# A change to a kernel

A Trainium2 kernel in raw Bass. Each change is traced through the code before it is run; then its result is given, and at the end why.

## The inputs

From the reference program:

~~~python
kernel_name = 'mk_adaln_ffn_d4_seqx_r4_2518c5'
~~~

The reference program's inputs, by name, type and shape:

~~~text
x: float32 [4, 512, 512]
fside_BxSxS_0: float32 [4, 512, 512]
cond_512: float32 [4, 128]
L0_cond_w: float32 [512]
L0_cond_u: float32 [512]
L0_ffn_w1: float32 [2048, 512]
L0_ffn_b1: float32 [2048]
L0_ffn_ln_g: float32 [2048]
L0_ffn_ln_b: float32 [2048]
L0_ffn_w2: float32 [512, 2048]
L0_ffn_b2: float32 [512]
L1_cond_w: float32 [512]
L1_cond_u: float32 [512]
L1_ffn_w_up: float32 [1024, 512]
L1_ffn_w_down: float32 [512, 1024]
L2_cond_w: float32 [512]
L2_cond_u: float32 [512]
L2_ffn_W_gate: float32 [8, 512]
L2_ffn_w_gate_proj: float32 [8, 512, 256]
L2_ffn_w_up_proj: float32 [8, 512, 256]
L2_ffn_w_down_proj: float32 [8, 256, 512]
L3_cond_w: float32 [512]
L3_cond_u: float32 [512]
L3_ffn_SU_ug: float32 [512]
L3_ffn_SU_dp: float32 [2048]
L3_ffn_Wscale_ug: float32 [4096]
L3_ffn_Wscale_dp: float32 [512]
L3_ffn_W_up: float32 [2048, 512]
L3_ffn_W_gate: float32 [2048, 512]
L3_ffn_W_down: float32 [512, 2048]
~~~

## The kernel

This version passes the check below. Parts that the changes do not touch are left out, as marked.

~~~python
from contextlib import ExitStack
import concourse.bass as bass
from concourse import mybir
F32 = mybir.dt.float32
F32R = mybir.dt.float32r
BF16 = mybir.dt.bfloat16
F16 = mybir.dt.float16
U32 = mybir.dt.uint32
ALU = mybir.AluOpType
ACT = mybir.ActivationFunctionType
AXIS = mybir.AxisListType
ds = bass.ds
P = 128
LAYERS = 4
BATCH, TIME, CH = 4, 512, 512
TOK = BATCH * TIME
CT = CH // P
TILES = TOK // P
TPB = TIME // P
UNITS = CT * BATCH
FF0, FF1, FF3 = 2048, 1024, 2048
# ... lines 22 to 33 left out
ROUTE_COLS = sum(width for _, width in ROUTE_CONSTANTS)
EPS = 1e-5
# ... lines 36 to 46 left out
    def at(self, i):
        return self.sem, self.start + (i + 1) * self.step
def due(j, lag, n, every=1):
    i, left = divmod(j - lag, every)
    return range(i, i + 1) if left == 0 and 0 <= i < n else ()
# ... lines 52 to 79 left out
class Tables:
# ... lines 81 to 105 left out
    def set_constants(self, eng):
# ... lines 107 to 111 left out
        eng.memset(c["minus_half"][:, :], -0.5)
# ... lines 113 to 170 left out
class Ternary:
# ... lines 172 to 179 left out
    def round(self, eng, i):
        raw, inv = self.raw[i % self.slots], self.c["wscale_inv"]
# ... lines 182 to 188 left out
    def __init__(self, core, scope, c, d, out, layer, slots, gate=None, preloads=(), banks=(),
                 first=0, count=UNITS, tiles=None, added=()):
        self.preloads, self.layer, self.c, self.banks = preloads, layer, c, banks
        self.core, self.slots, self.gate, self.count = core, slots, gate, count
# ... lines 193 to 206 left out
    def E(self, name):
        return self.e.setdefault(name, self.core.event(self.tag + name))
# ... lines 209 to 393 left out
        eng.activation(r0, fd, ACT.Ln, bias=self.c["tiny"][:, :]).then_inc(*self.E("ln").inc)
# ... lines 395 to 400 left out
        eng.activation(r0, r0, ACT.Exp, scale=-1.0).then_inc(*self.E("recip").inc)
# ... lines 402 to 427 left out
def front(core, c, d, z_out, down_mid):
# ... lines 429 to 431 left out
    E = lambda n: e.setdefault(n, core.event(f"front_{n}"))
# ... lines 433 to 436 left out
    with ExitStack() as s:
# ... lines 438 to 442 left out
        junk = core.sb(s, "front_junk", [P, CT * FF0 // 4], BF16)
        pieces = [d["w12"][:, 1, k:k + PIECE] for k in range(0, CT * FF0, PIECE)]
        pieces += [d["wud"][:, t, k:k + PIECE] for t in range(2) for k in range(0, CT * FF1, PIECE)]
        N1, N2, NU = CT, CT * FF0 // PIECE, CT * FF1 // PIECE
# ... lines 447 to 453 left out
        half = CT * FF0 // 4
# ... lines 455 to 488 left out
        def _(eng):
            def total(n):
# ... lines 491 to 494 left out
                else:
                    eng.wait_ge(*E("scales").at(0))
# ... lines 497 to 540 left out
        def _(eng):
# ... lines 542 to 550 left out
            def scale(n):
                eng.wait_ge(*E("total").at(n))
                for at, size in ((((0, 1), P * CT * FF0),), (((1, 2), P * CT * FF0), ((2, 4), P * CT * FF1)))[n]:
                    at = slice(*at)
                    last = eng.tensor_scalar(c["wscales"][:, at], p_sum[:, at], 1.0 / size, EPS, ALU.mult, ALU.max)
                last.then_inc(*E("scales").inc)
                eng.wait_ge(*E("scales").at(n))
                at = slice(0, 1) if n == 0 else slice(1, 4)
                eng.reciprocal(c["wscale_inv"][:, at], c["wscales"][:, at]).then_inc(*E("inverse").inc)
# ... lines 560 to 585 left out
def layer0(core, c, d, z_in, wkv_out, tern):
    nc = core.nc
    e = {}
    def E(name):
        return e.setdefault(name, core.event(f"l0_{name}"))
    FT = FF0 // P
# ... lines 592 to 594 left out
    with ExitStack() as s:
# ... lines 596 to 599 left out
        a, n, qt2 = pair("a", FF0), pair("n", FF0), pair("qt2_", FF0, BF16)
        ident16, ident16_ready = core.sb(s, "l0_ident16", [P, P], F16), E("ident16")
        y = pair("y", CH)
        diag = [core.sb(s, "l0_diag", [P, P], F32)] * 2
        junk = core.sb(s, "l0_junk", [P, CH], BF16)
        ss1, m1, rr1, mr1, iv1, c1, dq1 = (col(x) for x in ("ss1", "m1", "rr1", "mr1", "iv1", "c1", "dq1"))
        rdq1 = col("rdq1")
        mean, ss2, rstd, ss3, m3 = (col(x) for x in ("mean", "ss2", "rstd", "ss3", "m3"))
        rr3, mr3, iv3, c3, dq3 = (col(x) for x in ("rr3", "mr3", "iv3", "c3", "dq3"))
        rows = {k: core.sb(s, f"l0_row_{k}", [P, w], F32) for k, w in (("b1", FF0), ("g", FF0), ("b", FF0), ("b2", CH))}
        p_z = p_t = core.banks(s, "l0_pz", [P, CH])
        p_a = core.banks(s, "l0_pa", [P, FF0])
# ... lines 612 to 643 left out
        def _(eng):
# ... lines 645 to 653 left out
                eng.wait_ge(*E("qm1").at(i))
                for k in range(CT):
                    last = eng.matmul(p_t[:, k * P:(k + 1) * P], low_half(qm1[p], k), ident16[:, :], start=True, stop=True)
                last.then_inc(*E("cols_of_q1").inc)
            def bias(i, p):
                if i == 0:
                    eng.wait_ge(*bias_in.at(0))
                eng.wait_ge(*E("diag").at(i))
                if i >= 1:
                    eng.wait_ge(*E("silu").at(i - 1))
                if i >= 3:
                    eng.wait_ge(*E("qt2").at(i - 3))
                for m in range(FF0 // 512):
                    eng.matmul(p_a[:, m * 512:(m + 1) * 512], diag[p][:, :], rows["b1"][:, m * 512:(m + 1) * 512],
                               start=True, stop=False)
            def up(i, p):
                eng.wait_ge(*E("qt1").at(i))
                for m in range(FF0 // 512):
                    for k in range(CT):
                        last = eng.matmul(p_a[:, m * 512:(m + 1) * 512], qt1[p][:, k * P:(k + 1) * P],
                                          w1[:, k * FF0 + m * 512:k * FF0 + (m + 1) * 512],
                                          start=False, stop=(k == CT - 1))
                last.then_inc(*E("up").inc)
            def cols_of_q2(i, p):
                eng.wait_ge(*E("qm2").at(i))
                eng.wait_ge(*E("silu").at(up_to_last(i + 2)))
                for k in range(FT):
                    last = eng.matmul(p_a[:, k * P:(k + 1) * P], low_half(n[p], k), ident16[:, :], start=True, stop=True)
                last.then_inc(*E("cols_of_q2").inc)
            def down(i, p):
                eng.wait_ge(*E("qt2").at(i))
                if i >= 1:
                    eng.wait_ge(*E("x").at(i - 1))
                eng.wait_ge(*tern.signed.at(W2_PARTS - 1))
                for k in range(FT):
                    last = eng.matmul(p_y[:, :], qt2[p][:, k * P:(k + 1) * P], w2[:, k * CH:(k + 1) * CH],
                                      start=(k == 0), stop=(k == FT - 1))
                last.then_inc(*E("down").inc)
            def cols_of_y(i, p):
                eng.wait_ge(*E("y").at(i))
                for k in range(CT):
                    last = eng.transpose(p_x[:, k * P:(k + 1) * P], y[p][:, k * P:(k + 1) * P], c["ident"][:, :])
                last.then_inc(*E("cols_of_y").inc)
            for j in range(TILES + 4):
                for i in due(j, 1, TILES):
                    w.den_on_tensor(eng, i, i % w.slots)
                for i in due(j, 1, TILES):
                    bias(i, i % 2)
                for i in due(j, 0, TILES):
                    rows_of_z(i, i % 2)
                for i in due(j, 1, TILES):
                    up(i, i % 2)
                for i in due(j, 4, TILES):
                    down(i, i % 2)
                for i in due(j, 1, TILES):
                    w.num_on_tensor(eng, i, i % w.slots)
                for i in due(j, 3, TILES):
                    cols_of_q2(i, i % 2)
                for i in due(j, 4, TILES):
                    cols_of_y(i, i % 2)
                for i in due(j, 0, TILES):
                    cols_of_q1(i, i % 2)
        @block.scalar
        def _(eng):
            def squares1(i, p):
                eng.wait_ge(*E("rows_of_z").at(i))
                if i >= 1:
                    eng.wait_ge(*E("ss1").at(i - 1))
                if i >= 2:
                    eng.wait_ge(*E("rr1_v").at(i - 2))
                eng.activation(junk[:, :], p_z[:, :], ACT.Square, accum_out=ss1[p][:, :]).then_inc(*E("ss1").inc)
            def q1_cols(i, p):
                eng.wait_ge(*E("cols_of_q1").at(i))
                if i >= 2:
                    eng.wait_ge(*E("up").at(i - 2))
                eng.activation(qt1[p][:, :], p_t[:, :], ACT.Identity, bias=c["neg_of_half"][:, :]).then_inc(*E("qt1").inc)
            def diagonal(i, p):
                eng.wait_ge(*E("rdq1").at(i))
                if i >= 1:
                    eng.wait_ge(*E("up").at(i - 1))
# ... lines 734 to 739 stand in the diff
                eng.activation(a[p][:, :], p_a[:, :], ACT.Silu, scale=dq1[p][:, :]).then_inc(*E("silu").inc)
            def gelu(i, p):
                eng.wait_ge(*E("silu").at(i))
                if i >= 2:
                    eng.wait_ge(*E("mean").at(i - 2))
                eng.activation(a[p][:, :], a[p][:, :], ACT.Gelu, accum_out=mean[p][:, :]).then_inc(*E("gelu").inc)
            def squares2(i, p):
                eng.wait_ge(*E("mean").at(i))
                if i >= 2:
                    eng.wait_ge(*E("rstd_v").at(i - 2))
                    eng.wait_ge(*E("cols_of_q2").at(i - 2))
                eng.activation(n[p][:, :], a[p][:, :], ACT.Square, bias=mean[p][:, :], accum_out=ss2[p][:, :]).then_inc(*E("ss2").inc)
            def squares3(i, p):
                eng.wait_ge(*E("n").at(i))
                if i >= 2:
                    eng.wait_ge(*E("rr3_v").at(i - 2))
                eng.activation(a[p][:, :], n[p][:, :], ACT.Square, accum_out=ss3[p][:, :]).then_inc(*E("ss3").inc)
            def q2_cols(i, p):
                eng.wait_ge(*E("cols_of_q2").at(i))
                if i >= 2:
                    eng.wait_ge(*E("down").at(i - 2))
                eng.activation(qt2[p][:, :], p_a[:, :], ACT.Identity, bias=c["neg_of_half"][:, :]).then_inc(*E("qt2").inc)
            eng.preload_act_table_set(EXP_LN_TABLES)
            for j in range(TILES + 3):
                for i in due(j, 1, TILES):
                    w.recip_ln(eng, i, i % w.slots)
                for i in due(j, 3, TILES):
                    squares3(i, i % 2)
                for i in due(j, 0, TILES):
                    squares1(i, i % 2)
                for i in due(j, 0, TILES):
                    w.exps(eng, i, i % w.slots)
                for i in due(j, 1, TILES):
                    w.recip_exp(eng, i, i % w.slots)
                for i in due(j, 1, TILES):
                    silu(i, i % 2)
                for i in due(j, 1, TILES):
                    gelu(i, i % 2)
                for i in due(j, 0, TILES):
                    diagonal(i, i % 2)
                for i in due(j, 1, TILES):
                    w.take_num(eng, i, i % w.slots)
                for i in due(j, 3, TILES):
                    q2_cols(i, i % 2)
                for i in due(j, 1, TILES):
                    squares2(i, i % 2)
                for i in due(j, 0, TILES):
                    q1_cols(i, i % 2)
                for k in (2 * j, 2 * j + 1):
                    if k < len(tern.parts):
# ... lines 790 to 857 stand in the diff
                    eng.wait_ge(*rows_in.at(2))
                if i >= 2:
                    eng.wait_ge(*E("cols_of_q2").at(i - 2))
                eng.scalar_tensor_tensor(n[p][:, :], a[p][:, :], mean[p][:, :], rows["g"][:, :], ALU.add, ALU.mult).then_inc(*E("t").inc)
                eng.wait_ge(*E("t").at(i))
                eng.scalar_tensor_tensor(n[p][:, :], n[p][:, :], rstd[p][:, :], rows["b"][:, :], ALU.mult, ALU.add).then_inc(*E("n").inc)
            def max3(i, p):
                eng.wait_ge(*E("n").at(i))
# ... lines 866 to 881 stand in the diff
            def residual(i, p):
                eng.wait_ge(*E("cols_of_y").at(i))
                eng.tensor_tensor(x_tile(i), x_tile(i), t3(p_x[:, :]), ALU.add).then_inc(*E("x").inc)
            eng.tensor_copy(ident16[:, :], c["ident"][:, :]).then_inc(*ident16_ready.inc)
            for j in range(TILES + 4):
                for i in due(j, 0, TILES):
# ... lines 888 to 899 stand in the diff
                    scales3(i, i % 2)
                for i in due(j, 0, TILES):
                    scales1(i, i % 2)
                for i in due(j, 3, TILES):
# ... lines 904 to 918 stand in the diff
                for i in due(j, 1, TILES):
# ... lines 920 to 927 stand in the diff
def layer1(core, c, d, ratio, wkv_out, down_mid, down_full, load_up):
    nc = core.nc
    e = {}
    def E(name):
        return e.setdefault(name, core.event(f"l1_{name}"))
    OT = FF1 // P
    r_in = core.dma_event("l1_ratio_loaded")
    with ExitStack() as s:
        pair = lambda n, w, dt=F32: core.pair(s, f"l1_{n}_", [P, w], dt)
        col = lambda n: core.pair(s, f"l1_{n}_", [P, 1], F32)
        rt, gate = pair("rt", CH), pair("gate", CH)
        z = gate
        qm1, qt1 = pair("qm1_", CH), pair("qt1_", CH, BF16)
        h, sums, hh, hl = pair("h", FF1), pair("sums", FF1), pair("hh", FF1, F32R), pair("hl", FF1, F32R)
        ident16, ident16_ready = core.sb(s, "l1_ident16", [P, P], F16), E("ident16")
        qm2, qt2, y = pair("qm2_", FF1), pair("qt2_", FF1, BF16), pair("y", CH)
        m1, c1, dq1, ds1 = (col(x) for x in ("m1", "c1", "dq1", "ds1"))
        m2, iv2, c2, dq2 = (col(x) for x in ("m2", "iv2", "c2", "dq2"))
        p_z = p_t = core.banks(s, "l1_pz", [P, CH])
        p_u = core.banks(s, "l1_pu", [P, FF1])
        p_g = core.banks(s, "l1_pg", [P, FF1])
        p_y = p_x = core.banks(s, "l1_py", [P, CH])
        p_h = core.banks(s, "l1_ph", [P, CH])
        x_tile = lambda i: c["x"][:, :, ds(i * P, P)]
        t3 = lambda ap: ap.rearrange("p (k t) -> p k t", t=P)
        H = core.sb(s, "H_layer1", [P, 1, CT, CT, P], F32R)
        hadamard_row = lambda k: H[:, 0, k, :, :].rearrange("p b q -> p (b q)")
        H_built, H_last = core.event("l1_hadamard"), 6
        wu, wd = c["wut"], c["wdt"]
        H16, h16_in = core.sb(s, "H16", [P, P], F32), core.event("h16_loaded", 16)
        every16 = lambda t: t.rearrange("(m s) n -> m (s n)", s=FF3 // P)
        dt = WholeTransform(core, s, lambda i: every16(down_mid)[:, ds(i * CH, CH)],
                            lambda i: every16(down_full)[:, ds(i * CH, CH)], H16, p_h, "down_second")
        w = Wkv(core, s, c, d, wkv_out, 2, 2, preloads=("recip",), added=("both", "later", "num"),
                banks=[core.banks(s, "l1_wkv", [P, TIME])])
        block = s.enter_context(nc.Block())
        @block.sync
        def _(eng):
            eng.dma_start(H16[:, :], d["had_tiles"]).then_inc(*h16_in.inc)
            def load(i, p):
                if i >= 2:
                    eng.wait_ge(*E("z").at(i - 2))
                eng.dma_start(t3(rt[p][:, :]), ratio.rearrange("p (k t) -> p k t", k=CT)[:, :, ds(i * P, P)]).then_inc(*r_in[p].inc)
            for j in range(TILES + 4):
                for i in due(j, 0, TILES):
                    load(i, i % 2)
                for i in due(j, 0, TILES):
                    w.load_exps(eng, i, i % w.slots)
                for i in due(j, 1, TILES):
                    w.load_values(eng, i, i % w.slots)
                for i in due(j, 3, TILES):
                    w.store(eng, i, i % w.slots)
                for i in due(j, 2, TILES):
                    dt.load(eng, i, i % 2)
                for i in due(j, 4, TILES):
                    dt.store(eng, i, i % 2)
                for m in due(j, 2, UP_AHEAD):
                    load_up(eng, m)
            w.stored(eng)
            dt.all_stored(eng)
        @block.tensor
        def _(eng):
            def hadamard_z(i, p):
                eng.wait_ge(*H_built.at(H_last))
                eng.wait_ge(*E("z").at(i))
                if i >= 1:
                    eng.wait_ge(*E("qt1").at(i - 1))
                for k in range(CT):
                    last = eng.matmul(p_z[:, :], z[p][:, k * P:(k + 1) * P], hadamard_row(k).bitcast(F32),
                                      start=k == 0, stop=k == CT - 1)
                last.then_inc(*E("rows_of_z").inc)
            def cols_of_q1(i, p):
                eng.wait_ge(*ident16_ready.at(0))
                eng.wait_ge(*E("qm1").at(i))
                for k in range(CT):
                    last = eng.matmul(p_t[:, k * P:(k + 1) * P], low_half(qm1[p], k), ident16[:, :], start=True, stop=True)
                last.then_inc(*E("cols_of_q1").inc)
            def up(i, p):
                eng.wait_ge(*E("qt1").at(i))
                if i >= 1:
# ... lines 1008 to 1071 left out
        def _(eng):
            def round1(i, p):
                eng.wait_ge(*E("c1").at(i))
                if i >= 2:
                    eng.wait_ge(*E("cols_of_q1").at(i - 2))
                eng.activation(qm1[p][:, :], p_z[:, :], ACT.Identity, bias=c["pos_round16"][:, :],
                                    scale=c1[p][:, :]).then_inc(*E("qm1").inc)
# ... lines 1079 to 1157 left out
        def _(eng):
# ... lines 1159 to 1175 left out
            def scales(i, p, m, iv, cc, dq, unit, wscale, tag):
                eng.wait_ge(*E("m" + tag).at(i))
                eng.tensor_scalar(m[p][:, :], m[p][:, :], unit, EPS, ALU.mult, ALU.max).then_inc(*E("mk" + tag).inc)
                eng.wait_ge(*E("mk" + tag).at(i))
                eng.reciprocal(iv[p][:, :], m[p][:, :]).then_inc(*E("iv" + tag).inc)
                if i >= 2:
                    eng.wait_ge(*E("dq_used" + tag).at(i - 2))
                eng.tensor_scalar(dq[p][:, :], m[p][:, :], wscale, 1.0 / 127.0, ALU.mult, ALU.mult).then_inc(*E("dq" + tag).inc)
                eng.wait_ge(*E("iv" + tag).at(i))
                if i >= 2:
                    eng.wait_ge(*E("qm" + tag).at(i - 2))
                eng.tensor_scalar(cc[p][:, :], iv[p][:, :], unit, 127.0, ALU.mult, ALU.mult).then_inc(*E("c" + tag).inc)
            e["dq_used2"] = E("y")
            def max1(i, p):
                eng.wait_ge(*E("rows_of_z").at(i))
                if i >= 2:
                    eng.wait_ge(*E("dq1").at(i - 2))
                eng.tensor_reduce(m1[p][:, :], p_z[:, :], AXIS.X, ALU.max, apply_absolute_value=True).then_inc(*E("m1").inc)
            def scales1(i, p):
                eng.wait_ge(*E("m1").at(i))
                eng.tensor_scalar(m1[p][:, :], m1[p][:, :], 1.0 / 127.0, EPS * CH ** 0.5 / 127.0, ALU.mult, ALU.max).then_inc(*E("mk1").inc)
# ... lines 1197 to 1199 left out
                eng.reciprocal(c1[p][:, :], m1[p][:, :]).then_inc(*E("c1").inc)
                if i >= 2:
                    eng.wait_ge(*E("ds1").at(i - 2))
                eng.tensor_scalar(dq1[p][:, :], m1[p][:, :], c["wscales"][:, 2:3], CH ** -0.5, ALU.mult, ALU.mult).then_inc(*E("dq1").inc)
                eng.wait_ge(*E("dq1").at(i))
                if i >= 2:
                    eng.wait_ge(*E("c2").at(i - 2))
                eng.tensor_scalar(ds1[p][:, :], dq1[p][:, :], dq1[p][:, :], FF1 ** -0.5, ALU.mult, ALU.mult).then_inc(*E("ds1").inc)
# ... lines 1208 to 1217 left out
            def scales2(i, p):
                eng.wait_ge(*E("ds1").at(i))
                scales(i, p, m2, iv2, c2, dq2, ds1[p][:, :], c["wscales"][:, 3:4], "2")
# ... lines 1221 to 1264 left out
class LayerStart:
    def __init__(self, core, scope, d, up_front):
# ... lines 1267 to 1274 left out
        self.diag = [[sb(f"in3_diag{k}_{t}", [P, P]) for t in range(TPB)] for k in range(2)]
# ... lines 1276 to 1285 left out
class LayerInput:
    def __init__(self, core, scope, c, d, ratio, banks, spare, start):
        self.core, self.c, self.d, self.ratio = core, c, d, ratio
# ... lines 1289 to 1294 left out
        self.minus_H, self.su, self.diag = start.minus_H, start.su_ug, start.diag
# ... lines 1296 to 1299 left out
    def E(self, name):
        return self.e.setdefault(name, self.core.event(f"in3_{name}"))
# ... lines 1302 to 1319 left out
    def diagonals(self, eng, i):
        if i >= 1:
            eng.wait_ge(*self.E("cols_of_y").at(CT * (i - 1) + CT - 1))
        for t in range(TPB):
            for k in range(2):
                weight = self.c["moe_weight"][:, i * TPB + t, k:k + 1]
                last = eng.tensor_scalar(self.diag[k][t][:, :], self.c["ident"][:, :], weight, None, ALU.mult)
        last.then_inc(*self.E("diag").inc)
    def cols_of_y(self, eng, i):
        eng.wait_ge(*self.E("diag").at(i))
        for t in range(TPB):
            eng.wait_ge(*self.gathered[i % 2 * TPB + t].at(i // 2 * 2 + 1))
            for o in range(CT):
                for k in range(2):
                    last = eng.matmul(self.banks[:, o, t * P:(t + 1) * P], self.parts[i % 2][k][t][:, o * P:(o + 1) * P],
                                      self.diag[k][t][:, :], start=k == 0, stop=k == 1)
# ... lines 1336 to 1402 left out
def experts(core, c, d, ratio, ratio3, up_front, up_in, block, start):
    nc = core.nc
    e = {}
    def E(name, step=1):
        return e.setdefault(name, core.event(f"moe_{name}", step))
# ... lines 1408 to 1418 left out
    with ExitStack() as s:
# ... lines 1420 to 1424 left out
        columns_of, at = {}, 0
        for name, width in ROUTE_CONSTANTS:
            columns_of[name], at = consts[:, at:at + width], at + width
        before, number, index, lane = (columns_of[n] for n in ("before", "number", "index", "lane"))
# ... lines 1429 to 1544 left out
        def _(eng):
# ... lines 1546 to 1600 left out
            def gate_up(j):
# ... lines 1602 to 1605 left out
                if j >= 2:
                    eng.wait_ge(*E("silu").at(j - 2))
# ... lines 1608 to 1690 left out
        def _(eng):
# ... lines 1692 to 1718 left out
            def silu(j):
# ... lines 1720 to 1722 left out
                eng.activation(sg[j % HS][:, :], p_gu[j % 2][:, 0:EXP_H], ACT.Silu).then_inc(*E("silu").inc)
# ... lines 1724 to 1743 left out
            for j in range(TURNS + 2):
# ... lines 1745 to 1754 left out
                for n in block_of(j, 1, 0):
                    silu(n)
# ... lines 1757 to 1768 left out
                for n in block_of(j, 1, 1):
                    silu(n)
# ... lines 1771 to 1776 left out
                for n in block_of(j, 1, 2):
                    silu(n)
                for n in block_of(j, 1, 3):
                    silu(n)
# ... lines 1781 to 1788 left out
                for n in block_of(j, 1, 4):
                    silu(n)
# ... lines 1791 to 1833 left out
        def _(eng):
# ... lines 1835 to 1913 left out
            def hidden(j):
                eng.wait_ge(*E("silu").at(j))
# ... lines 1916 to 2008 left out
def gated_ffn(core, c, d, ratio, block, before, start):
    nc = core.nc
    e = {}
    def E(name, step=1):
        return e.setdefault(name, core.event(f"ffn3_{name}", step))
# ... lines 2014 to 2016 left out
    with ExitStack() as s:
# ... lines 2018 to 2060 left out
        def _(eng):
# ... lines 2062 to 2071 left out
            def silu(i, slot, t):
# ... lines 2073 to 2079 left out
                eng.activation(hf[t], p_g[t][:, :], ACT.Silu, scale=scale).then_inc(*E(f"silu{t}").inc)
# ... lines 2081 to 2089 left out
            silu(0, 0, 0)
            high_h(0, 0, 0)
            inp.gate_and_round(eng, 1)
            silu(0, 0, 1)
            high_h(0, 0, 1)
            inp.round_transformed(eng, 1)
            silu(1, 1, 0)
            high_h(1, 1, 0)
            inp.gate_and_round(eng, 2)
            silu(1, 1, 1)
            high_h(1, 1, 1)
            inp.round_transformed(eng, 2)
            silu(2, 2, 0)
            high_h(2, 2, 0)
            inp.gate_and_round(eng, 3)
            silu(2, 2, 1)
# ... lines 2106 to 2108 left out
            for i in range(3, N):
                for t in range(HT):
                    silu(i, i % U, t)
# ... lines 2112 to 2138 left out
        def _(eng):
            def product(i, slot, which, t):
                tok = slice(slot % BATCH * TIME, (slot % BATCH + 1) * TIME)
                ps, free, done = (p_g[t], f"silu{t}", f"gate{t}") if which == "gate" else (p_u[t], f"h{t}", f"up{t}")
# ... lines 2143 to 2208 left out
        def _(eng):
# ... lines 2210 to 2215 left out
            def hidden(i, slot, t):
                eng.wait_ge(*E(f"up{t}").at(i))
                eng.wait_ge(*E(f"silu{t}").at(i))
# ... lines 2219 to 2243 left out
            eng.tensor_scalar(up_s[:, :, 0:HT], up_s[:, :, 0:HT], CH ** -0.5, None, ALU.mult).then_inc(*E("scales").inc)
            eng.wait_ge(*E("scales").at(0))
# ... lines 2246 to 2273 left out
def build(nc, d, out):
    ctx = ExitStack()
    with ctx:
        core = Core(nc, ctx)
# ... lines 2278 to 2284 left out
        c = {
# ... lines 2286 to 2288 left out
            "wscales": sb("wscales", [P, 4]), "wscale_inv": sb("wscale_inv", [P, 4]),
# ... lines 2290 to 2295 left out
        for k, n in enumerate(("neg_round", "pos_round", "minus_half", "tiny", "minus_tiny", "neg_of_half", "pos_round16")):
# ... lines 2297 to 2307 left out
        with ExitStack() as s:
            front(core, c, d, of_layer(0), down_mid)
            PART = 1024
            parts = [(d["w12"][:, 1, k:k + PART], c["w2t"][:, k:k + PART], 1) for k in range(0, CT * FF0, PART)]
# ... lines 2312 to 2332 left out
    I = {k: np.asarray(v) for k, v in inputs.items()}
# ... lines 2334 to 2384 left out
~~~

## The check

Each version is built for the chip and then run in the instruction-level simulator with its race detector on. The run must end, and the outputs must be finite and agree with the reference within bounds. A version can fail by a data race, a semaphore race, a deadlock, NaN or inf, wrong values, a read of memory that it has not written, or a refusal by the build. The simulator fills memory that was never written with NaN and refuses most reads of bytes that still belong to an earlier tile. The race detector takes semaphore waits and drains, with what follows from them, as order. Queue order serves between TensorE's matmuls and transposes, except in the row-tile case below; on another engine it does not order a compute instruction's write after an earlier compute instruction's read, whatever the distance. It also counts as data races, when nothing orders them, two engines on one PSUM bank and 32-partition quadrant, reads included; two matmuls from different row tiles of one tiling mode into one bank and quadrant; and two Pool instructions in which different Q7 cores both read or both write the same 16 partitions, the cores being counted from each operand's start partition. A wait on an engine's compute instruction covers its earlier compute instructions. Most reads of SBUF or PSUM bytes last written under another tensor's name are refused, padding included.

## Change 1, to the kernel above

~~~diff
--- before.py
+++ after.py
@@ -734,6 +734,7 @@
                 eng.activation(diag[p][:, :], c["ident"][:, :], ACT.Identity, scale=rdq1[p][:, :]).then_inc(*E("diag").inc)
             def silu(i, p):
                 eng.wait_ge(*E("up").at(i))
+                eng.wait_ge(*E("dq1").at(i))
                 if i >= 2:
                     eng.wait_ge(*E("t").at(i - 2))
                     eng.wait_ge(*E("ss3").at(i - 2))
@@ -790,68 +791,86 @@
                         tern.sign(eng, k)
         @block.gpsimd
         def _(eng):
-            def rsqrt(out, p, i, name):
+            def root(out, ss, width, i, p, name, last_use):
+                eng.wait_ge(*E("ss" + name[-1]).at(i))
+                if i >= 2:
+                    eng.wait_ge(*E(last_use).at(i - 2))
+                eng.tensor_scalar(out[p][:, :], ss[p][:, :], width * EPS, None, ALU.add).then_inc(*E(name + "_v").inc)
                 eng.wait_ge(*E(name + "_v").at(i))
                 eng.tensor_tensor(out[p][:, :], out[p][:, :], c["minus_half"][:, :], ALU.pow).then_inc(*E(name).inc)
             def rsqrt1(i, p):
-                rsqrt(rr1, p, i, "rr1")
-            def rsqrt2(i, p):
-                rsqrt(rstd, p, i, "rstd")
+                root(rr1, ss1, CH, i, p, "rr1", "c1")
             def rsqrt3(i, p):
-                rsqrt(rr3, p, i, "rr3")
+                root(rr3, ss3, FF0, i, p, "rr3", "c3")
+            def deviation(i, p):
+                eng.wait_ge(*E("ss2").at(i))
+                if i >= 2:
+                    eng.wait_ge(*E("n").at(i - 2))
+                eng.tensor_scalar(rstd[p][:, :], ss2[p][:, :], 1.0 / FF0, EPS, ALU.mult, ALU.add).then_inc(*E("rstd_v").inc)
+                eng.wait_ge(*E("rstd_v").at(i))
+                eng.tensor_tensor(rstd[p][:, :], rstd[p][:, :], c["minus_half"][:, :], ALU.pow).then_inc(*E("rstd").inc)
+            def negative_mean(i, p):
+                eng.wait_ge(*E("gelu").at(i))
+                eng.tensor_scalar(mean[p][:, :], mean[p][:, :], -1.0 / FF0, None, ALU.mult).then_inc(*E("mean").inc)
+            def unscale(dq, mr, width, wscale, i, p, tag, last_use):
+                eng.wait_ge(*E("mr" + tag).at(i))
+                if i >= 2:
+                    eng.wait_ge(*E(last_use).at(i - 2))
+                eng.tensor_scalar(dq[p][:, :], mr[p][:, :], wscale, width ** 0.5 / 127.0, ALU.mult, ALU.mult).then_inc(*E("dq" + tag).inc)
+            def unscale1(i, p):
+                unscale(dq1, mr1, CH, c["wscales"][:, 0:1], i, p, "1", "silu")
+            def unscale3(i, p):
+                unscale(dq3, mr3, FF0, c["wscales"][:, 1:2], i, p, "3", "y")
+            def inverse1(i, p):
+                eng.wait_ge(*E("iv1").at(i))
+                if i >= 2:
+                    eng.wait_ge(*E("diag").at(i - 2))
+                eng.tensor_scalar(rdq1[p][:, :], iv1[p][:, :], c["wscale_inv"][:, 0:1], 127.0 * CH ** -0.5,
+                                  ALU.mult, ALU.mult).then_inc(*E("rdq1").inc)
             for j in range(TILES + 3):
                 for i in due(j, 3, TILES):
                     rsqrt3(i, i % 2)
                 for i in due(j, 0, TILES):
                     rsqrt1(i, i % 2)
-                for i in due(j, 2, TILES):
-                    rsqrt2(i, i % 2)
                 for i in due(j, 0, TILES):
                     w.products(eng, i, i % w.slots)
+                for i in due(j, 3, TILES):
+                    unscale3(i, i % 2)
+                for i in due(j, 0, TILES):
+                    inverse1(i, i % 2)
+                for i in due(j, 0, TILES):
+                    unscale1(i, i % 2)
+                for i in due(j, 1, TILES):
+                    negative_mean(i, i % 2)
+                for i in due(j, 1, TILES):
+                    deviation(i, i % 2)
         @block.vector
         def _(eng):
-            def mean_square(out, ss, width, i, p, ready, name, last_use):
-                eng.wait_ge(*E(ready).at(i))
-                if i >= 2:
-                    eng.wait_ge(*E(last_use).at(i - 2))
-                eng.tensor_scalar(out[p][:, :], ss[p][:, :], 1.0 / width, EPS, ALU.mult, ALU.add).then_inc(*E(name + "_v").inc)
-            def scales(i, p, m, rr, mr, iv, cc, dq, wscale, tag):
+            def scales(i, p, m, rr, mr, iv, cc, width, tag):
                 eng.wait_ge(*E("rr" + tag).at(i))
                 eng.wait_ge(*E("m" + tag).at(i))
-                eng.tensor_scalar(mr[p][:, :], m[p][:, :], rr[p][:, :], EPS, ALU.mult, ALU.max).then_inc(*E("mr" + tag).inc)
+                if i >= 2:
+                    eng.wait_ge(*E("dq" + tag).at(i - 2))
+                eng.tensor_scalar(mr[p][:, :], m[p][:, :], rr[p][:, :], EPS * width ** -0.5, ALU.mult, ALU.max).then_inc(*E("mr" + tag).inc)
                 eng.wait_ge(*E("mr" + tag).at(i))
+                if tag == "1" and i >= 2:
+                    eng.wait_ge(*E("rdq1").at(i - 2))
                 eng.reciprocal(iv[p][:, :], mr[p][:, :]).then_inc(*E("iv" + tag).inc)
-                if i >= 2:
-                    eng.wait_ge(*E("dq_used" + tag).at(i - 2))
-                eng.tensor_scalar(dq[p][:, :], mr[p][:, :], wscale, 1.0 / 127.0, ALU.mult, ALU.mult).then_inc(*E("dq" + tag).inc)
                 eng.wait_ge(*E("iv" + tag).at(i))
                 eng.tensor_scalar(cc[p][:, :], iv[p][:, :], rr[p][:, :], 127.0, ALU.mult, ALU.mult).then_inc(*E("c" + tag).inc)
-            e["dq_used1"], e["dq_used3"] = E("silu"), E("y")
             def max1(i, p):
                 eng.wait_ge(*E("rows_of_z").at(i))
                 if i >= 2:
                     eng.wait_ge(*E("mr1").at(i - 2))
                 eng.wait_ge(*E("ss1").at(i))
                 eng.tensor_reduce(m1[p][:, :], p_z[:, :], AXIS.X, ALU.max, apply_absolute_value=True).then_inc(*E("m1").inc)
-            def mean_square1(i, p):
-                mean_square(rr1, ss1, CH, i, p, "ss1", "rr1", "c1")
             def scales1(i, p):
-                scales(i, p, m1, rr1, mr1, iv1, c1, dq1, c["wscales"][:, 0:1], "1")
+                scales(i, p, m1, rr1, mr1, iv1, c1, CH, "1")
             def quant1(i, p):
                 eng.wait_ge(*E("c1").at(i))
                 if i >= 2:
                     eng.wait_ge(*E("cols_of_q1").at(i - 2))
                 eng.tensor_scalar(qm1[p][:, :], p_z[:, :], c1[p][:, :], ROUND16, ALU.mult, ALU.add).then_inc(*E("qm1").inc)
-            def inverse1(i, p):
-                eng.wait_ge(*E("dq1").at(i))
-                if i >= 2:
-                    eng.wait_ge(*E("diag").at(i - 2))
-                eng.reciprocal(rdq1[p][:, :], dq1[p][:, :]).then_inc(*E("rdq1").inc)
-            def negative_mean(i, p):
-                eng.wait_ge(*E("gelu").at(i))
-                eng.tensor_scalar(mean[p][:, :], mean[p][:, :], -1.0 / FF0, None, ALU.mult).then_inc(*E("mean").inc)
-            def deviation(i, p):
-                mean_square(rstd, ss2, FF0, i, p, "ss2", "rstd", "n")
             def centred(i, p):
                 eng.wait_ge(*E("rstd").at(i))
                 if i == 0:
@@ -866,16 +885,15 @@
                 if i >= 2:
                     eng.wait_ge(*E("mr3").at(i - 2))
                 eng.tensor_reduce(m3[p][:, :], n[p][:, :], AXIS.X, ALU.max, apply_absolute_value=True).then_inc(*E("m3").inc)
-            def mean_square3(i, p):
-                mean_square(rr3, ss3, FF0, i, p, "ss3", "rr3", "c3")
             def scales3(i, p):
-                scales(i, p, m3, rr3, mr3, iv3, c3, dq3, c["wscales"][:, 1:2], "3")
+                scales(i, p, m3, rr3, mr3, iv3, c3, FF0, "3")
             def quant2(i, p):
                 eng.wait_ge(*E("c3").at(i))
                 eng.wait_ge(*E("ss3").at(i))
                 eng.tensor_scalar(n[p][:, :], n[p][:, :], c3[p][:, :], ROUND16, ALU.mult, ALU.add).then_inc(*E("qm2").inc)
             def y_out(i, p):
                 eng.wait_ge(*E("down").at(i))
+                eng.wait_ge(*E("dq3").at(i))
                 if i >= 2:
                     eng.wait_ge(*E("cols_of_y").at(i - 2))
                 eng.scalar_tensor_tensor(y[p][:, :], p_y[:, :], dq3[p][:, :], rows["b2"][:, :], ALU.mult, ALU.add).then_inc(*E("y").inc)
@@ -888,12 +906,8 @@
                     w.cap(eng, i, i % w.slots)
                 for i in due(j, 1, TILES):
                     w.scan_n(eng, i, i % w.slots)
-                for i in due(j, 3, TILES):
-                    mean_square3(i, i % 2)
                 for i in due(j, 0, TILES):
                     w.scan_d(eng, i, i % w.slots)
-                for i in due(j, 0, TILES):
-                    mean_square1(i, i % 2)
                 for i in due(j, 0, TILES):
                     max1(i, i % 2)
                 for i in due(j, 3, TILES):
@@ -904,15 +918,11 @@
                     quant2(i, i % 2)
                 for i in due(j, 0, TILES):
                     quant1(i, i % 2)
-                for i in due(j, 0, TILES):
-                    inverse1(i, i % 2)
                 for i in due(j, 4, TILES):
                     y_out(i, i % 2)
                 for i in due(j, 2, TILES):
                     centred(i, i % 2)
                 for i in due(j, 1, TILES):
-                    negative_mean(i, i % 2)
-                for i in due(j, 1, TILES):
                     w.newton(eng, i, i % w.slots)
                 for i in due(j, 4, TILES):
                     residual(i, i % 2)
@@ -920,8 +930,6 @@
                     w.quotient(eng, i, i % w.slots)
                 for i in due(j, 2, TILES):
                     max3(i, i % 2)
-                for i in due(j, 1, TILES):
-                    deviation(i, i % 2)
                 for k in (2 * j, 2 * j + 1):
                     if k < len(tern.parts):
                         tern.round(eng, k)
~~~

### Trace

1. The diff, hunk by hunk.
 - Scalar `silu` gains `eng.wait_ge(*E("dq1").at(i))`.
 - Gpsimd: `rsqrt` and `rsqrt2` go. `root`, `deviation`, `negative_mean`, `unscale1/3` and `inverse1` arrive, writing the [P,1] pairs rr1, rr3, rstd, mean, dq1, dq3, rdq1.
 - Vector: `mean_square` goes. `scales` loses its dq write and its `dq_used` wait, and gains waits on dq(i-2) and, for tag "1", rdq1(i-2). Its floor becomes `EPS * width ** -0.5`.
 - `y_out` gains a wait on dq3(i).
 - The vector schedule drops mean_square3, mean_square1, inverse1, negative_mean and deviation.

2. Arithmetic. Formerly rr = (ss/w + EPS)^-0.5. Now `ss + width * EPS` raised to -0.5 gives rr/√w. The floor is divided by √w too, so mr is mr/√w and iv is √w·iv. The product cc = iv·rr·127 is unchanged. dq = mr·wscale·√w/127 recovers the old value. rdq1 = iv·wscale_inv·127·CH^-0.5 equals 127/(mr_old·wscale), the reciprocal of dq1. Widths are CH for "1" and FF0 for "3" on both engines. `"ss" + name[-1]` gives ss1 and ss3. rstd keeps its 1/FF0 form. Only rounding differs.

3. Operands on Pool. Every new operand is a [P,1] SBUF column (ss, mr, iv, mean, rstd, wscales, wscale_inv, minus_half); none is p_z, p_a or p_y, so the Trainium skill's rule that GpSimd cannot touch PSUM is respected. All columns start at partition 0, so each Q7 core stays on its own 16 partitions. wscale_inv column 0 is written in `front` at n == 0 by `eng.reciprocal(c["wscale_inv"][:, at], ...)`, under that name, and front's calls come before layer0's.

4. Are rr1 and rr3 ordered? root(i) waits ss(i), and at i = 2 waits c(0). The c(0) instruction and the earlier mr(0) are the vector readers of slot 0, and a wait on c(0) covers both. The pow waits for `_v`, and `scales` waits for rr. ss1[p] is rewritten by squares1(2) after rr1_v(0), whose increment now comes from the gpsimd reader itself. squares3 does the same with rr3_v. Closed.

5. Is mr overwritten while gpsimd reads it? unscale(0) reads mr[0]; scales(2) waits `dq(0)` before writing. The other reader, the reciprocal iv(0), runs on vector, where queue order does not order the write after a read. scales(2) waits m(2), a vector instruction issued after it, and that wait covers iv(0). iv1[0] is read by inverse1(0) on gpsimd and by c1(0) on vector: rdq1(0) closes the first and m1(2) the second. iv3 has only the vector reader.

6. The removed `dq_used` wait was silu(i-2) or y(i-2), which also stood between quant1(i-2) reading c1[p] and the rewrite of c1[p]. Does that leave c1 open? quant1(0) issues at j = 0, max1(2) at j = 2, and scales1(2) waits m1(2), covering quant1(0). For c3: quant2(0) is at j = 3, max3(2) at j = 4 and scales3(2) at j = 5, whose m3(2) wait covers it. The removal leaves nothing open here.

7. dq and rdq1 writers. unscale1(2) waits silu(0), the reader of dq1[0]; silu(0) itself waited dq1(0), so the older write is covered too. unscale3(2) waits y(0), and `y_out` waits dq3(0). inverse1(2) waits diag(0), which waited rdq1(0). iv1(i) and mr1(i) are waited before the reads. diagonal(i) still waits rdq1(i).

8. mean and rstd. negative_mean(i) waits gelu(i); squares2(i) waits mean(i). centred(i) has no direct wait on mean, but it waits rstd(i), a later gpsimd instruction, which covers it. gelu(2) rewriting mean[0] waits mean(0), and silu(2) just before waited t(0), the vector reader. t(0) follows rstd(0), which follows ss2(0), the scalar reader. deviation(2) waits n(0), the last reader of rstd[0]. centred also writes n[p] after squares2 wrote it as scratch: rstd(i) comes after rstd_v(i), which waited ss2(i).

9. Waits lost with the vector blocks. mean_square1's ss1 wait survives in `max1`, so scalar and vector do not meet on the p_z bank. mean_square3's ss3 wait survives in `quant2`. deviation's ss2 wait survives through rstd. gelu was waited only for mean. What the left-out Wkv lines need of their own is not shown.

10. Deadlock, j = 0. Gpsimd: rsqrt1(0), products(0), inverse1(0), unscale1(0). squares1(0) feeds rsqrt1; vector max1(0) then scales1(0) need rr1(0) and give mr1(0), iv1(0). Scalar diagonal(0) needs rdq1(0). No loop.
 Middle, j = 8. rsqrt3(5) needs squares3(5), from n(5), centred at j = 7, whose rstd(5) came from gpsimd at j = 6. rsqrt1(8) needs squares1(8), then products(8). unscale3(5) needs mr3(5) and y(3), made at vector j = 7. inverse1(8) and unscale1(8) need scales1(8) and silu(6) of scalar j = 7. negative_mean(7) needs gelu(7), which follows silu(7): up(7), dq1(7) from gpsimd j = 7, t(5), ss3(5). deviation(7) needs squares2(7), which sits after diagonal(8) and q2_cols(5). The former needs rdq1(8), already issued. The latter needs qm2(5) at vector j = 8, before centred(6), whose rstd(6) is from gpsimd j = 7. squares2(7) needs mean(7), earlier on gpsimd. No printed edge turns back.

11. Last trips, TILES = 16. Gpsimd runs j to 18: deviation(15) at 16, unscale3(15) at 18. Vector y_out(15) at j = 19 needs dq3(15), present. scales3(15) at j = 18 waits dq3(13), issued at 16. All sixteen increments exist for each moved name.

12. Semaphores. rr1_v, rr3_v, rstd_v, mean, dq1, dq3 and rdq1 move wholly to gpsimd; each still has one incrementing engine and one increment per tile, so no wait can be met by a different engine's increment.

13. Weighing. The riskiest new access is c1/c3 being rewritten without the old silu and y waits; `eng.wait_ge(*E("m" + tag).at(i))` closes it. Next is mr, closed by dq(i-2). The remaining doubt lies in left-out Wkv lines that might have leaned on a dropped vector wait. The forecast is a pass.

Verdict before the run: it passes the check (chance of passing: 88 in 100).

### Result

The version passed the check. It also gave the right result on a Trainium2 chip.

## Why change 1 passed

A near version failed with a data race:

~~~text
RaceCondition: Single-core race (core 0)
READ(l0_dq1_0) without proper synchronization with prior op WRITE(l0_dq1_0) which is Pool instruction #10, but this READ is only synchronized with Pool instructions through #9.
Prior Instruction I-3704 :  PL TensorScalarPtr wait:S[wkv0_0_loaded1]>=65 out=[dt.float32@l0_dq1_0_set:[[1, 128], [1, 1]]] in=[dt.float32@l0_mr1_0_set:[[1, 128], [1, 1]], dt.float32@wscales_set:[[4, 128], [1, 1]], 0.17816863777928757] op0=AluOpType.mult reverse0=False op1=AluOpType.mult reverse1=False apply_transpose=False is_tensor_scalar_addr=False is_scalar_tensor_tensor=False is_tensor_tensor_scan=False negate_second_output=False  update:S[wkv0_0_loaded0]++1
[cut]
~~~

From that version to this one:

~~~diff
--- before.py
+++ after.py
@@ -735,4 +735,5 @@
             def silu(i, p):
                 eng.wait_ge(*E("up").at(i))
+                eng.wait_ge(*E("dq1").at(i))
                 if i >= 2:
                     eng.wait_ge(*E("t").at(i - 2))
~~~

The change moves the `dq1` write from vector to Pool and swaps its place relative to `rdq1`. Before, `inverse1` read `dq1` (`eng.reciprocal(rdq1[p][:, :], dq1[p][:, :])`), so `silu`, reached through `rdq1` → `diag` → `bias` → `up`, was ordered after the `dq1` write. Now `inverse1` reads `iv1` and runs on Pool before `unscale1`, so that chain ends one instruction too early. `silu` reads `dq1[p]` as `scale=dq1[p][:, :]`, and at tile 0 only the added `eng.wait_ge(*E("dq1").at(i))` orders it. From tile 1 on, `squares2(i-1)` stands before `silu(i)` on scalar, and its wait on `mean(i-1)`, which Pool issues after `unscale1(i)`, covers the write as well.

The near version lacks that line. Its message names the Pool write of `l0_dq1_0` as instruction #10, reading `l0_mr1_0` and `wscales` with factor 0.178168, which is `CH ** 0.5 / 127.0`: `unscale1`. The read is synchronized only through #9, which fits `inverse1`, issued just before it. The message prints no reader; `silu` is the only reader of `dq1` left in the printed lines of `layer0`, and the one-line repair stands in it.

The deciding rule, from the check's terms and the message: a wait on an engine's compute instruction covers its earlier compute instructions, not a later one. The last `y_out` needs its own `dq3` wait for a like reason (for the earlier tiles `scales3(i+1)`, just before it on vector, waits for `rr3(i+1)`, which Pool issues after `unscale3(i)`); a version without that one was not run.

The trace in hindsight. Step 7 comes nearest: it cites "silu(0) itself waited dq1(0)", but to cover the older write. No step traces what `silu` would have without that wait, the chain that reaches only `rdq1`.

Step 13 ranks "c1/c3 being rewritten" as the riskiest access; the near run raced on the `dq1` read instead. That ranking is a judgement that missed.

Step 12 speaks for event names only: the message shows `unscale1` updating `S[wkv0_0_loaded0]`, so events share semaphores through `event` code left out. Step 3's "front's calls come before layer0's" also rests partly on left-out lines. The pass settles the Wkv doubt and semaphore sharing for the check; the chip run gave the right result.

To carry over. When a value's write moves to another engine, and the value another wait used to imply is now computed from a different input, check whether each reader's wait chain still reaches that write or stops at an earlier instruction on the new engine.
